# A change to a kernel

A Trainium2 kernel in raw Bass. Each change is traced through the code before it is run; then its result is given, and at the end why.

## The inputs

From the reference program:

~~~python
kernel_name = 'mk_xattn_ffn_d1_seqx_r4_0ca18f'
~~~

The reference program's inputs, by name, type and shape:

~~~text
x: float32 [16, 128, 1024]
ctx_4096: float32 [16, 128, 1024]
L0_xattn_Wq: float32 [512, 128]
L0_xattn_Wk: float32 [512, 128]
L0_xattn_Wv: float32 [512, 128]
L0_xattn_Wo: float32 [128, 512]
L0_xattn_bo: float32 [128]
L0_xattn_g: float32 [1, 128, 1]
L0_ffn_Wq: float32 [64, 1024]
L0_ffn_Wr: float32 [48, 64]
L0_ffn_aux_keys: float32 [256, 64]
L0_ffn_aux_values: float32 [256, 1024]
L0_ffn_Wvd: float32 [64, 1024]
L0_ffn_Wvu: float32 [1024, 64]
L0_ffn_Wu1: float32 [256, 1024]
L0_ffn_bu1: float32 [256]
L0_ffn_Wu2: float32 [1, 256]
L0_ffn_bu2: float32 [1]
L0_ffn_gate_w1: float32 []
L0_ffn_gate_bias: float32 []
L0_ffn_log_rel: float32 [256]
~~~

## The kernel

This version passes the check below. Parts that the changes do not touch are left out, as marked.

~~~python
import concourse.bass as bass
from concourse import mybir
from contextlib import ExitStack
F32 = mybir.dt.float32
F32R = mybir.dt.float32r
ALU = mybir.AluOpType
ACT = mybir.ActivationFunctionType
AX = mybir.AxisListType.X
P = 128
B = 16
C = 128
N = 1024
H, DH = 8, 64
HD = H * DH
T = HD // P
J = N // P
HALF = N // 2
# ... lines 18 to 23 stand in the diff
MOVED = 16 * QUAD * QUAD
BY_BLOCKS = (0, 1)
BY_PE = tuple(i for i in range(4) if i not in BY_BLOCKS)
OUT_ORDER = BY_PE + BY_BLOCKS
# ... lines 28 to 30 left out
BOT, RDIM, NSLOT, TOPK, VB = 64, 48, 256, 8, 64
UH = N // 4
UQ = UH + BOT
NEG = -3.0e38
TAU_LOW, TAU_HIGH, EARLY_EXIT = 0.5, 2.0, 0.05
def wait(engine, sem, value):
    if value > 0:
        engine.wait_ge(sem, value)
def place(h):
# ... lines 40 to 46 stand in the diff
    with ctx:
        def sb(name, shape, dt=F32, scope=ctx):
            return scope.enter_context(nc.sbuf_tensor(name, shape, dt))
        def sem(name):
            return ctx.enter_context(nc.semaphore(name))
        X = sb("x_all", [P, B, N])
        ident = sb("ident", [P, P])
        ones = sb("ones", [P, P])
        half_neg = sb("half_neg", [P, B])
        mv2 = sb("mv2", [P, B, 2])
        rstd2 = sb("rstd2", [P, B, 1])
        nb2 = sb("nb2", [P, B, 1])
        one_rstd2 = sb("one_rstd2", [P, B, 1])
# ... lines 60 to 62 left out
        qs_sb = sb("qs_sb", [P, 2, N])
        qt = sb("qt", [P, len(BY_BLOCKS), N])
        junk = sb("junk", [P, 4, C])
        mt_sb = sb("mt_sb", [P, 2, T, C])
# ... lines 67 to 74 stand in the diff
        nkm = sb("nkm", [P, T])
        ksum = sb("ksum", [P, 2, T])
        krec = sb("krec", [P, T])
        l2 = sb("l2", [P, J])
# ... lines 79 to 82 left out
        osum = sb("osum", [P, 2])
# ... lines 84 to 102 left out
        ekT = sb("ekT", [P, T, QUAD, J * BLK], scope=att)
        ctxT = sb("ctxT", [P, 2, J, C], scope=att)
        g_sb = sb("g_sb", [P, HD], scope=att)
# ... lines 106 to 111 stand in the diff
        WoT_in = stage[:, 3 * HD:4 * HD].rearrange("p (t c) -> p t c", t=T)
        stage2 = X[:, B - 4:, :].rearrange("p b n -> p (b n)")
        valuesT = stage2[:, 0:2 * N].rearrange("p (j s) -> p j s", j=J)
        WvdT = stage2[:, 2 * N:2 * N + HD].rearrange("p (j d) -> p j d", j=J)
        keysT = stage2[0:BOT, 2 * N + HD:2 * N + HD + NSLOT]
        WrT = stage2[0:BOT, 3 * N:3 * N + RDIM]
        Wr_in = stage2[0:RDIM, 3 * N + 64:3 * N + 64 + BOT]
# ... lines 119 to 133 stand in the diff
        gate_w = sb("gate_w", [P, 1], scope=ffn)
        gate_b = sb("gate_b", [P, 1], scope=ffn)
        half3 = sb("half3", [P, 3], scope=ffn)
        varh = sb("varh", [P, B], scope=ffn)
# ... lines 138 to 161 left out
        q_slot = ps("q_slot", [P, N])
        k_slot = ps("k_slot", [P, N])
        turn = ps("turn", [P, N])
        gm = ps("gm", [P, HALF])
        ob = ps("ob", [P, HALF])
        slot = [k_slot, q_slot]
# ... lines 168 to 190 stand in the diff
        ident_in = sem("ident_in")
        side_in = sem("side_in")
# ... lines 193 to 196 left out
        ctx_loaded = sem("ctx_loaded")
# ... lines 198 to 209 stand in the diff
        vv_copied = sem("vv_copied")
# ... lines 211 to 228 left out
        k_exp = sem("k_exp")
        k_T = sem("k_T")
        k_moved = [sem(f"k_moved{k}") for k in range(2)]
# ... lines 232 to 236 left out
        mt_copied = sem("mt_copied")
        mt_biased = sem("mt_biased")
        q_prod = sem("q_prod")
        q_max = sem("q_max")
        q_sub = sem("q_sub")
# ... lines 242 to 250 left out
        o_back = sem("o_back")
# ... lines 252 to 255 left out
        o_copied = sem("o_copied")
        bo_halved = sem("bo_halved")
        l2_sum = sem("l2_sum")
# ... lines 259 to 264 stand in the diff
        mv2_done = sem("mv2_done")
        ve2_done = sem("ve2_done")
        rstd2_done = sem("rstd2_done")
        mr2_done = sem("mr2_done")
        one_rstd2_done = sem("one_rstd2_done")
        nb2_done = sem("nb2_done")
        wuq_hi = sem("wuq_hi")
        wuq_lo = sem("wuq_lo")
        query_ones = sem("query_ones")
        half3_done = sem("half3_done")
        varh_step = sem("varh_step")
        logv_done = sem("logv_done")
# ... lines 277 to 285 stand in the diff
        units_biased = sem("units_biased")
        rows_copied = sem("rows_copied")
        rows_T = sem("rows_T")
        query_done = sem("query_done")
# ... lines 290 to 298 left out
        masked = sem("masked")
        outside_done = sem("outside_done")
        logits_ready = sem("logits_ready")
# ... lines 302 to 313 left out
        y_ready = sem("y_ready")
# ... lines 315 to 321 stand in the diff
            return MOVED * b - MOVED // 2 if b else 0
        @block.sync
        def _(sp):
            def load_ctx(b):
                wait(sp, ctx_hi_done, b)
                wait(sp, ctx_lo_done, b)
# ... lines 328 to 333 left out
            def move_k(b, half):
                sp.wait_ge(k_T, 4 * b + 2 * half + 2)
                wait(sp, g_prod, 2 * (b - 1) + half + 1)
                for q in range(QUAD):
                    for a in range(QUAD // 2 if b == 0 or (b, half) == (B - 1, 1) else QUAD):
                        sp.dma_start(ekT[q * BLK:(q + 1) * BLK, 2 * half:2 * half + 2, a, :],
                                     kt[a * BLK:(a + 1) * BLK, 2 * half:2 * half + 2,
                                        q * J * BLK:(q + 1) * J * BLK]).then_inc(k_moved[half], 16)
            def q_out(b):
                sp.wait_ge(q_blocks, 2 * b + 2)
# ... lines 344 to 353 stand in the diff
                for src, dst in ((Wu2_row.broadcast_to([P, UH]), Wu2[:, :]),
                                 (bu2_row.broadcast_to([P, 1]), bu2[:, :]),
                                 (gate_w_row.broadcast_to([P, 1]), gate_w[:, :]),
                                 (gate_b_row.broadcast_to([P, 1]), gate_b[:, :])):
                    sp.dma_start(dst, src).then_inc(ffn_in, 16)
                sp.dma_start(WvuT_in[:, :], WvuT_raw).then_inc(wvu_in, 16)
# ... lines 360 to 362 left out
            sp.dma_start(WqT_in, WqT_raw).then_inc(q_weights_in, 16)
            sp.dma_start(Wv_in, Wv_rows).then_inc(head_weights_in, 16)
            sp.dma_start(WoT_in, WoT_rows).then_inc(head_weights_in, 16)
            load_ctxT(0)
            load_ctx(1)
# ... lines 368 to 374 stand in the diff
                    load_x(b + 1)
                if 2 <= b < B:
# ... lines 377 to 382 stand in the diff
                    load_ctx(b + 2)
                if has(b):
# ... lines 385 to 390 stand in the diff
            parts = 0
            for b in range(B - BY_VECTOR, B):
                for cols in last_parts(b):
                    parts += 1
                    sp.wait_ge(y_last, parts)
                    sp.dma_start(out[b][:, cols], y_out[:, b % YB, cols]).then_inc(out_stored[b % YB], 16)
# ... lines 397 to 399 left out
        def _(pe):
# ... lines 401 to 449 left out
            def o_pair(b, n_out):
# ... lines 451 to 463 left out
                for n in range(2):
                    j = 2 * i + n
                    for t in range(T):
                        q = (by_blocks if i in BY_BLOCKS else by_pe)[:, t, n, :]
                        last = nc.tensor.matmul(ob[:, (j % 4) * C:(j % 4 + 1) * C], q, mt_sb[:, b % 2, t, :],
# ... lines 469 to 475 stand in the diff
                    else:
                        cols = turn[:, j * P:(j + 1) * P]
                    last = nc.tensor.transpose(cols, o_sb[:, b % 2, j, :], ident[:, :])
                last.then_inc(o_T, 1)
            def head_products():
                pe.wait_ge(head_weights_in, 16 * 2)
                for h in range(H):
                    r = DH * (h % 2)
                    last = nc.tensor.matmul(turn[:, place(h) * C:(place(h) + 1) * C], Wv_in[r:r + DH, h // 2, :],
                                            WoT_in[r:r + DH, h // 2, :], start=True, stop=True)
                last.then_inc(u_prod, 1)
            def value_products(s):
                pe.wait_ge(values_in, 16 * 2)
                for j in range(J):
                    last = nc.tensor.matmul(ob[:, s * VB:(s + 1) * VB], valuesT[:, j, s * P:(s + 1) * P],
                                            WvdT[:, j, :], start=(j == 0), stop=(j == J - 1))
                last.then_inc(vv_prod, 1)
            def router_product():
                pe.wait_ge(table_in, 16 * TABLES)
                nc.tensor.matmul(ob[0:RDIM, NSLOT:2 * NSLOT], WrT, keysT, start=True, stop=True).then_inc(rk_prod, 1)
            def score_product():
# ... lines 497 to 516 stand in the diff
                        last = nc.tensor.matmul(dst[:, 0:UQ], hT[a][:, k, j, :], WuqT[c][:, j, :],
# ... lines 518 to 565 stand in the diff
            def take_turn(user, b, i=0):
# ... lines 567 to 576 left out
            for b in range(PERIODS):
                p, o, e = b - 1, b - 2, b - 3
                for i in range(4):
# ... lines 580 to 613 left out
                    if b == 0 and i == 3:
# ... lines 615 to 623 stand in the diff
                hidden_step(b)
            def w_transpose(b, k):
                pe.wait_ge(w_done, b + 1)
                wait(pe, wT_copied, b)
                for s in range(NSLOT // P):
                    last = nc.tensor.transpose(w_psum[:, s * C:(s + 1) * C], w_sb[:, k, s * P:(s + 1) * P],
                                               ident[:, :])
# ... lines 631 to 636 stand in the diff
                                            stop=(s == NSLOT // P - 1))
# ... lines 638 to 645 stand in the diff
                    pe.wait_ge(y_last, b - 2 - (B - BY_VECTOR) + 1)
                for n in range(2):
                    cols = slice(n * HALF, (n + 1) * HALF)
                    nc.tensor.matmul(slot[k][:, cols], zT[:, k, :], WvuT_hi[:, cols], start=True, stop=False)
                    last = nc.tensor.matmul(slot[k][:, cols], zT[:, k, :], WvuT_lo[:, cols], start=False, stop=True)
                last.then_inc(f_prod, 1)
# ... lines 652 to 666 left out
        def _(act):
# ... lines 668 to 708 left out
            def move_last():
                act.wait_ge(k_T, 4 * B)
                act.wait_ge(g_prod, 2 * (B - 1))
                for q in range(QUAD):
                    for a in range(QUAD // 2, QUAD):
                        nc.scalar.dma_start(ekT[q * BLK:(q + 1) * BLK, 2:4, a, :],
                                            kt[a * BLK:(a + 1) * BLK, 2:4, q * J * BLK:(q + 1) * J * BLK]).then_inc(k_moved[1], 16)
            def o_copy(b, half):
                act.wait_ge(o_prod, 4 * b + 2 * (half + 1))
# ... lines 718 to 723 stand in the diff
                               ob[:, :].rearrange("p (j c) -> p j c", c=C)).then_inc(o_copied, 1)
            def o_square(b, half):
                act.wait_ge(o_copied, 2 * b + half + 1)
                wait(act, rn_pow, b)
                wait(act, l2_sum, 2 * b + half)
                first = 2 * OUT_ORDER[2 * half]
                for j in range(first, first + 4):
                    last = nc.scalar.activation(junk[:, j % 4, :], o_sb[:, b % 2, j, :], ACT.Square,
                                                accum_out=l2[:, j:j + 1])
# ... lines 733 to 742 stand in the diff
                wait(act, ve2_done, b)
                nc.scalar.activation(o_sb[:, b % 2, :, :].rearrange("p j c -> p (j c)"), X[:, b, :], ACT.Square,
                                     bias=nm2[:, b % 2:b % 2 + 1], accum_out=ssq[:, :]).then_inc(ssq_done, 1)
            def mt_scale(b):
                act.wait_ge(m_prod, b + 1)
                act.wait_ge(krec_done, b + 1)
                wait(act, o_prod, 4 * (b - 1))
# ... lines 750 to 764 stand in the diff
            def unit_sum(b, k):
                act.wait_ge(gelu_weighted, b + 1)
                nc.scalar.activation(units[:, k, :], units[:, k, :], ACT.Identity,
                                     accum_out=learned[:, b, :]).then_inc(learned_done, 1)
            def hidden_step(b):
                if b + 1 < B:
# ... lines 771 to 778 stand in the diff
                if 0 < b < B:
                    unit_sum(b - 1, (b - 1) % 2)
            for weights, raw, come, done in ((WkT, WkT_in, k_weights_in, k_weights),
                                             (WqT, WqT_in, q_weights_in, q_weights)):
                act.wait_ge(come, 16)
                nc.scalar.copy(weights[0][:, :], raw).then_inc(done, 1)
# ... lines 785 to 793 left out
            for b in range(PERIODS):
                p, o, e = b - 1, b - 2, b - 3
                for i in range(4):
# ... lines 797 to 811 left out
                    if has(qb) and qi in BY_PE:
# ... lines 813 to 820 stand in the diff
                        ctx_high(b + 1)
# ... lines 822 to 831 left out
                    if b == B and i == 2:
                        act.wait_ge(k_prod, 4 * B)
# ... lines 834 to 839 stand in the diff
                            x_high(b)
                    if b == 1 and i == 0:
                        act.wait_ge(u_prod, 1)
                        nc.scalar.mul(U[:, :, :].rearrange("p h c -> p (h c)"), turn[:, :],
                                      float(DH) ** -0.5).then_inc(u_done, 1)
# ... lines 845 to 854 left out
                    if b == 1 and i == 3:
                        act.wait_ge(b1_prod, 1)
                        nc.scalar.mul(scoreB[0:BOT, 0:NSLOT], ob[0:BOT, 0:NSLOT],
                                      float(RDIM) ** -0.5).then_inc(score_ready, 1)
                    if b == B and i == 1:
# ... lines 860 to 869 stand in the diff
                hidden_step(b)
            def softmax_exp(b, k):
                act.wait_ge(logits_ready, b + 1)
                wait(act, w_T, b - 1)
                nc.scalar.activation(w_sb[:, k, :], logits[:, k, :], ACT.Exp, bias=nlmax[:, k:k + 1],
                                     accum_out=wsum[:, b, :]).then_inc(w_done, 1)
# ... lines 876 to 908 left out
        def _(pool):
            def ctx_low(b):
                pool.wait_ge(ctx_hi_done, b + 1)
                nc.gpsimd.tensor_tensor(ctx_lo[:, b % 2, :], ctx_in[:, :], ctx_hi[:, b % 2, :].bitcast(F32),
                                        ALU.subtract).then_inc(ctx_lo_done, 1)
# ... lines 914 to 938 left out
            def norm_scale(b):
# ... lines 940 to 942 left out
                nc.gpsimd.tensor_tensor(rn[:, :], l2c[:, :], half_neg[:, 0:J], ALU.pow).then_inc(rn_pow, 1)
# ... lines 944 to 949 stand in the diff
                                        ALU.add).then_inc(x1_done, 1)
                nc.gpsimd.tensor_scalar(mv2[:, b, 0:1], osum[:, b % 2:b % 2 + 1], 1.0 / N, mv1[:, b, 0:1], ALU.mult,
                                        ALU.add).then_inc(mean2_done, 1)
# ... lines 953 to 956 left out
            def rstd2_pow(b):
# ... lines 958 to 961 left out
                nc.gpsimd.tensor_scalar(ve2[:, :], mv2[:, b, 1:2], LN_EPS, None, ALU.add).then_inc(ve2_done, 1)
                pool.wait_ge(ve2_done, b + 1)
                nc.gpsimd.tensor_tensor(rstd2[:, b, :], ve2[:, :], half_neg[:, 0:1], ALU.pow).then_inc(rstd2_done, 1)
                pool.wait_ge(rstd2_done, b + 1)
                nc.gpsimd.tensor_tensor(mr2[:, :], mv2[:, b, 0:1], rstd2[:, b, :], ALU.mult).then_inc(mr2_done, 1)
# ... lines 967 to 978 stand in the diff
            nc.gpsimd.memset(scoreB[BOT:P, :], 0.0).then_inc(score_zeros, 1)
            pool.wait_ge(score_zeros, 1)
            def move_k(half):
                pool.wait_ge(k_T, 2 * half + 2)
# ... lines 983 to 999 left out
            for b in range(PERIODS):
                p, o, e = b - 1, b - 2, b - 3
                for i in range(4):
                    if i == 0 and has(o):
                        mt_bias(o)
                    if i == 0 and 0 <= e - 1 < RESIDUAL_BY_VECTOR:
# ... lines 1006 to 1016 stand in the diff
                        rstd2_pow(e - 1)
                    if i == 3 and 0 <= e - 1 < RESIDUAL_BY_VECTOR:
# ... lines 1019 to 1032 stand in the diff
                pool.wait_ge(gate_done, 1)
# ... lines 1034 to 1040 stand in the diff
                                            ALU.subtract).then_inc(wvu_lo, 1)
# ... lines 1042 to 1051 left out
        def _(dve):
            V = nc.vector
# ... lines 1054 to 1100 left out
            def q_block_turn(b, i):
# ... lines 1102 to 1106 left out
                V.transpose(turned[:, n, :, :, :, :],
                            qs_sb[:, i % 2, :].rearrange("p (n t q x) -> p n t q x", n=2, t=T,
                                                         q=QUAD)).then_inc(q_blocks, 1)
# ... lines 1110 to 1117 stand in the diff
                for s in range(2):
                    V.bn_stats(st2[:, 6 * s:6 * s + 6], X[:, b, s * HALF:(s + 1) * HALF]).then_inc(stats2, 1)
                dve.wait_ge(stats2, 2 * (b - RESIDUAL_BY_VECTOR + 1))
                V.bn_aggr(mv2[:, b, :], st2[:, :]).then_inc(mv2_done, 1)
# ... lines 1122 to 1135 stand in the diff
            def unit_weights(b, k):
                dve.wait_ge(gelu_done, b + 1)
                V.tensor_tensor(units[:, k, :], units[:, k, :], Wu2[:, :], ALU.mult).then_inc(gelu_weighted, 1)
# ... lines 1139 to 1192 left out
            def finish(b, k):
                dve.wait_ge(oscale_done, b // 2 + 1)
                dve.wait_ge(f_prod, b + 1)
                dve.wait_ge(y_done, b + 1)
                wait(dve, out_stored[b % YB], 16 * (b // YB))
                for cols in last_parts(b):
# ... lines 1199 to 1206 stand in the diff
                    hT_low(b + 1, (b + 1) % 2)
# ... lines 1208 to 1215 stand in the diff
                if b == B:
# ... lines 1217 to 1223 left out
                if b == B:
                    logit_max(1)
# ... lines 1226 to 1235 stand in the diff
            weights_low(WkT, WkT_in, k_weights)
# ... lines 1237 to 1246 left out
            for b in range(PERIODS):
                p, o, e = b - 1, b - 2, b - 3
                for i in range(4):
# ... lines 1250 to 1272 left out
                        statistics(e - 1)
# ... lines 1274 to 1280 stand in the diff
                        V.tensor_tensor(WuqT[1][:, :, :], Wuq_in[:, :, :], WuqT[0][:, :, :].bitcast(F32),
                                        ALU.subtract).then_inc(wuq_lo, 1)
                    if early_step(b, i) >= 0:
                        hidden_step(early_step(b, i))
            statistics(B - 1)
            for n, src in enumerate((bu2, gate_w, gate_b)):
                last = V.tensor_scalar_mul(half3[:, n:n + 1], src[:, :], 0.5)
# ... lines 1288 to 1292 left out
            for b in range(EARLY, B + 1):
# ... lines 1294 to 1299 left out
                if b == EARLY + 5:
                    log_mean()
                hidden_step(b)
# ... lines 1303 to 1311 stand in the diff
                    top_mask(i)
# ... lines 1313 to 1331 left out
def layouts(a):
    import numpy as np
    def tiles(m):
        return m.reshape(-1, P, m.shape[1]).transpose(1, 0, 2)
# ... lines 1336 to 1343 stand in the diff
        "WkT_raw": a["L0_xattn_Wk"].T,
# ... lines 1345 to 1352 stand in the diff
        "keysT_raw": a["L0_ffn_aux_keys"].T,
        "WrT_raw": a["L0_ffn_Wr"].T,
# ... lines 1355 to 1372 left out
    attention_ffn_kernel(nc, out=out, **aps)
    r = run_bass_kernel_spmd(nc, [arrays], core_ids=[0])
    return r.results[0]["out"]
~~~

## The check

Each version is built for the chip and then run in the instruction-level simulator with its race detector on. The run must end, and the outputs must be finite and agree with the reference within bounds. A version can fail by a data race, a semaphore race, a deadlock, NaN or inf, wrong values, a read of memory that it has not written, or a refusal by the build. The simulator fills memory that was never written with NaN and refuses most reads of bytes that still belong to an earlier tile. The race detector takes semaphore waits and drains, with what follows from them, as order. Queue order serves between TensorE's matmuls and transposes, except in the row-tile case below; on another engine it does not order a compute instruction's write after an earlier compute instruction's read, whatever the distance. It also counts as data races, when nothing orders them, two engines on one PSUM bank and 32-partition quadrant, reads included; two matmuls from different row tiles of one tiling mode into one bank and quadrant; and two Pool instructions in which different Q7 cores both read or both write the same 16 partitions, the cores being counted from each operand's start partition. A wait on an engine's compute instruction covers its earlier compute instructions. Most reads of SBUF or PSUM bytes last written under another tensor's name are refused, padding included.

## Change 1, to the kernel above

~~~diff
--- before.py
+++ after.py
@@ -18,6 +18,7 @@
 PAIR = 2 * H
 EARLY = 8
 YB = 4
+HX = 3
 BY_VECTOR = 4
 BLK = 32
 QUAD = P // BLK
@@ -40,7 +41,7 @@
     return (h % 2) * (H // 2) + h // 2
 def turned_by_pe(b, i):
     return len(BY_PE) * b + sum(t <= i for t in BY_PE)
-def attention_ffn_kernel(nc, x, ctx_rows, ctx_cols, WqT_raw, WkT_raw, Wv_rows, WoT_rows, bo_row, g_col, Wuq_cols,
+def attention_ffn_kernel(nc, x, x_cols, ctx_rows, ctx_cols, WqT_raw, WkT_raw, Wv_rows, WoT_rows, bo_row, g_row, Wuq_cols,
                          Wvd_cols, values_cols, WvuT_raw, keysT_raw, WrT_raw, Wr_raw, bu1_row, Wu2_row, bu2_row,
                          gate_w_row, gate_b_row, log_rel_row, identity, out):
     ctx = ExitStack()
@@ -67,8 +68,7 @@
         o_sb = sb("o_sb", [P, 2, J, C])
         xn = sb("xn", [P, N])
         bo_bc = sb("bo_bc", [P, C])
-        g_in = sb("g_in", [P, 1])
-        gs = sb("gs", [P, 1])
+        g_bc = sb("g_bc", [P, C])
         qm = sb("qm", [P, PAIR])
         qsum = sb("qsum", [P, PAIR])
         qrec = sb("qrec", [P, 2, PAIR])
@@ -106,6 +106,7 @@
         U = sb("U", [P, H, C], scope=att)
         att.close()
         q_turned = nc.dram_tensor("q_turned", (2, P, QUAD, T * P), F32, kind="Internal").ap()
+        o_turned = nc.dram_tensor("o_turned", (B, P, N), F32, kind="Internal").ap()
         stage = q_hd[:, :, :].rearrange("p t n -> p (t n)")
         WqT_in, WkT_in = stage[:, 0:HD], stage[:, HD:2 * HD]
         Wv_in = stage[:, 2 * HD:3 * HD].rearrange("p (t c) -> p t c", t=T)
@@ -119,15 +120,17 @@
         rkT = stage2[0:RDIM, 3 * N + 256:3 * N + 256 + NSLOT]
         ffn = ExitStack()
         Wuq_in = sb("Wuq_in", [P, J, UQ], scope=ffn)
+        raw = Wuq_in[:, :, :].rearrange("p j u -> p (j u)")
+        WvuT_in, colsum = raw[:, 0:N], raw[:, N:N + UQ]
+        shift = raw[:, N + UQ:N + 3 * UQ].rearrange("p (k u) -> p k u", k=2)
+        bu1, Wu2 = raw[:, N + 3 * UQ:N + 4 * UQ], raw[:, N + 4 * UQ:N + 4 * UQ + UH]
         WuqT = [sb(f"WuqT{s}", [P, J, UQ], F32R, ffn) for s in ("_hi", "_lo")]
-        q_rows = sb("q_rows", [P, B, P], scope=ffn)
-        hbuf = sb("hbuf", [P, 2, N], scope=ffn)
-        bu1 = sb("bu1", [P, UH], scope=ffn)
+        hx = sb("hx", [P, HX, N], scope=ffn)
+        ho = sb("ho", [P, 2, N], scope=ffn)
+        q_rows = sb("q_rows", [P, 2, P], scope=ffn)
         hT = [sb(f"hT{s}", [P, 2, J, C], F32R, ffn) for s in ("_hi", "_lo")]
-        Wu2 = sb("Wu2", [P, UH], scope=ffn)
         units = sb("units", [P, 2, UH], scope=ffn)
         query = sb("query", [P, B, C], scope=ffn)
-        WvuT_in = sb("WvuT_in", [P, N], scope=ffn)
         WvuT_hi = sb("WvuT_hi", [P, N], F32R, ffn)
         WvuT_lo = sb("WvuT_lo", [P, N], F32R, ffn)
         bu2 = sb("bu2", [P, 1], scope=ffn)
@@ -168,23 +171,20 @@
         def k_psum(b, i):
             return q_slot if b == 0 and i % 2 else k_slot
         def unit_psum(b):
-            return gm if b < EARLY else turn[:, b % 2 * HALF:(b % 2 + 1) * HALF]
+            return k_slot[:, b % 2 * HALF:(b % 2 + 1) * HALF]
         def early_step(b, i):
             return 4 * (b - B - 1) + i
         small = [gm[:, :], ob[:, :]]
         w_psum = turn[:, 0:NSLOT]
         z_psum = turn[:, HALF:HALF + C]
         def score_psum(b):
-            return k_slot[:, b * HALF:(b + 1) * HALF] if b < 2 else small[b % 2]
+            return turn[:, b * HALF:(b + 1) * HALF] if b < 2 else small[b % 2]
         def query_psum(b):
-            return q_slot[:, b % 2 * HALF:b % 2 * HALF + P] if b >= B - 2 else small[b % 2][:, 0:P]
-        def queries(b):
-            if b == B:
-                return range(B - 2, B)
-            return range(2 * (b - EARLY - 1), 2 * (b - EARLY))
+            return q_slot[:, b % 2 * HALF:b % 2 * HALF + P]
         def last_parts(b):
             return [slice(0, HALF), slice(HALF, N)] if b == B - 1 else [slice(0, N)]
-        logtotal_psum = gm[:, HALF - 1:HALF]
+        logtotal_psum = q_slot[:, HALF - 1:HALF]
+        colsum_psum = k_slot[:, HALF:HALF + UQ]
         k_weights_in = sem("k_weights_in")
         q_weights_in = sem("q_weights_in")
         head_weights_in = sem("head_weights_in")
@@ -198,12 +198,13 @@
         ctxT_in = [sem(f"ctxT_in{k}") for k in range(2)]
         wuq_in = sem("wuq_in")
         ffn_in = sem("ffn_in")
+        bu1_in = sem("bu1_in")
         wvu_in = sem("wvu_in")
         out_stored = [sem(f"out_stored{k}") for k in range(YB)]
         consts = sem("consts")
         k_weights = sem("k_weights")
         q_weights = sem("q_weights")
-        gs_done = sem("gs_done")
+        g_scaled = sem("g_scaled")
         u_prod = sem("u_prod")
         u_done = sem("u_done")
         vv_prod = sem("vv_prod")
@@ -259,6 +260,8 @@
         l2_clamped = sem("l2_clamped")
         rn_pow = sem("rn_pow")
         o_scaled = sem("o_scaled")
+        o_final = sem("o_final")
+        o_stored = [sem(f"o_stored{k}") for k in range(2)]
         o_T = sem("o_T")
         x1_done = sem("x1_done")
         stats2 = sem("stats2")
@@ -277,9 +280,15 @@
         logsum_done = sem("logsum_done")
         logtotal = sem("logtotal")
         normv_step = sem("normv_step")
-        h_done = sem("h_done")
+        hx_in = [sem(f"hx_in{k}") for k in range(HX)]
+        ho_in = [sem(f"ho_in{k}") for k in range(2)]
+        h_added = sem("h_added")
+        colsum_prod = sem("colsum_prod")
+        colsum_done = sem("colsum_done")
+        shift_scaled = sem("shift_scaled")
+        shift_done = sem("shift_done")
+        bu1_ready = sem("bu1_ready")
         y_done = sem("y_done")
-        h_T = sem("h_T")
         hT_hi_done = sem("hT_hi_done")
         hT_lo_done = sem("hT_lo_done")
         units_prod = sem("units_prod")
@@ -315,7 +324,7 @@
         y_last = sem("y_last")
         block = ctx.enter_context(nc.Block())
         PERIODS = B + 3
-        TABLES, FFN_DMAS = 3, 5
+        TABLES, FFN_DMAS = 3, 4
         def has(b):
             return 0 <= b < B
         def moved(b):
@@ -344,10 +353,19 @@
                 wait(sp, q_back, 16 * QUAD * (b - 1))
                 sp.dma_start(q_turned[b % 2].rearrange("p q x -> p (q x)"),
                              qt[:, :, :].rearrange("p i x -> p (i x)")).then_inc(q_written, 16)
+            def load_hx(n):
+                wait(sp, hT_lo_done, n - HX + 1)
+                sp.dma_start(hx[:, n % HX, :], x_cols[n]).then_inc(hx_in[n % HX], 16)
+            def load_ho(n):
+                wait(sp, h_added, n - 1)
+                sp.wait_ge(o_stored[n % 2], 16 * (n // 2 + 1))
+                sp.dma_start(ho[:, n % 2, :], o_turned[n]).then_inc(ho_in[n % 2], 16)
             def ffn_tables():
-                for half in range(2):
-                    sp.wait_ge(k_moved[half], moved(B))
-                sp.dma_start(bu1[:, :], bu1_row.broadcast_to([P, UH])).then_inc(ffn_in, 16)
+                sp.wait_ge(wuq_lo, 1)
+                sp.dma_start(bu1[:, 0:UH], bu1_row.broadcast_to([P, UH])).then_inc(bu1_in, 16)
+                sp.wait_ge(q_prod, 4 * B)
+                load_ho(1)
+                load_hx(2)
                 sp.wait_ge(q_prod, 4 * B)
                 sp.wait_ge(g_prod, 2 * B)
                 sp.wait_ge(m_prod, B)
@@ -368,7 +386,7 @@
             load_x(1)
             sp.dma_start(ident[:, :], identity).then_inc(ident_in, 16)
             sp.dma_start(bo_bc[:, :], bo_row.broadcast_to([P, C])).then_inc(side_in, 16)
-            sp.dma_start(g_in[:, :], g_col).then_inc(side_in, 16)
+            sp.dma_start(g_bc[:, :], g_row.broadcast_to([P, C])).then_inc(side_in, 16)
             load_ctxT(1)
             for b in range(B + 1):
                 if 2 <= b + 1 < B:
@@ -377,6 +395,12 @@
                     load_ctxT(b)
                 if has(b):
                     move_k(b, 0)
+                if b == B:
+                    for half in range(2):
+                        sp.wait_ge(k_moved[half], moved(B))
+                    load_hx(0)
+                    load_ho(0)
+                    load_hx(1)
                 if has(b - 1):
                     q_out(b - 1)
                 if 2 <= b + 2 < B:
@@ -385,6 +409,10 @@
                     move_k(b, 1)
                 if b == B:
                     ffn_tables()
+            for n in range(2, B):
+                if n > 2:
+                    load_hx(n)
+                load_ho(n)
             for b in range(B - BY_VECTOR):
                 sp.wait_ge(y_ready, b + 1)
                 sp.dma_start(out[b], y_out[:, b % YB, :]).then_inc(out_stored[b % YB], 16)
@@ -469,7 +497,7 @@
                                                 start=(t == 0), stop=(t == T - 1))
                 last.then_inc(o_prod, 1)
             def o_turn(b):
-                pe.wait_ge(o_scaled, b + 1)
+                pe.wait_ge(o_final, b + 1)
                 for j in range(J):
                     if j // 2 in BY_BLOCKS:
                         cols = turn[:, 0:QUAD * P].rearrange("p (m a x) -> p a m x", m=QUAD, a=QUAD)[:, j, :, :]
@@ -497,20 +525,22 @@
                 pe.wait_ge(vv_copied, 1)
                 pe.wait_ge(rk_copied, 1)
                 nc.tensor.matmul(ob[0:BOT, 0:NSLOT], Wr_in, rkT, start=True, stop=True).then_inc(b1_prod, 1)
-            def h_transpose(b, k):
-                pe.wait_ge(h_done, b + 1)
-                wait(pe, hT_hi_done, b - 1)
-                wait(pe, hT_lo_done, b - 1)
-                for j in range(J):
-                    last = nc.tensor.transpose(slot[k][:, j * P:(j + 1) * P], hbuf[:, k, j * P:(j + 1) * P],
-                                               ident[:, :])
-                last.then_inc(h_T, 1)
+            def column_sums():
+                pe.wait_ge(k_exp, 4 * B)
+                pe.wait_ge(wuq_hi, 1)
+                pe.wait_ge(wuq_lo, 1)
+                for c in range(2):
+                    for j in range(J):
+                        last = nc.tensor.matmul(colsum_psum, ones[:, :].bitcast(F32R), WuqT[c][:, j, :],
+                                                start=(c == 0 and j == 0), stop=(c == 1 and j == J - 1))
+                last.then_inc(colsum_prod, 1)
             def hidden_products(b, k):
                 pe.wait_ge(hT_hi_done, b + 1)
                 pe.wait_ge(hT_lo_done, b + 1)
-                before = b if b < EARLY else b - 1
-                wait(pe, units_biased, before)
-                wait(pe, rows_copied, before)
+                if b == 1:
+                    pe.wait_ge(colsum_done, 1)
+                wait(pe, units_biased, b - 1)
+                wait(pe, rows_copied, b - 1)
                 dst = unit_psum(b)
                 for j in range(J):
                     for n, (a, c) in enumerate(((0, 0), (1, 0), (0, 1))):
@@ -518,48 +548,35 @@
                                                 start=(j == 0 and n == 0), stop=(j == J - 1 and n == 2))
                 last.then_inc(units_prod, 1)
             def query_transpose(b, k):
-                pe.wait_ge(rows_copied, max(b, EARLY - 1) + 1)
+                if b == 0:
+                    pe.wait_ge(q_sub, 4 * B)
+                    pe.wait_ge(query_ones, 1)
+                pe.wait_ge(rows_copied, b + 1)
                 wait(pe, query_done, b - 1)
-                nc.tensor.transpose(query_psum(b), q_rows[:, b, :], ident[:, :]).then_inc(rows_T, 1)
+                nc.tensor.transpose(query_psum(b), q_rows[:, k, :], ident[:, :]).then_inc(rows_T, 1)
             def score(b):
                 pe.wait_ge(query_done, b + 1)
                 if b >= 4:
                     pe.wait_ge(masked, b - 1)
                 nc.tensor.matmul(score_psum(b), query[:, b, :], scoreB[:, :], start=True, stop=True).then_inc(scores, 1)
             def hidden_step(b):
-                if b + 1 < B:
-                    if b == 0:
-                        pe.wait_ge(q_sub, 4 * B)
-                    h_transpose(b + 1, (b + 1) % 2)
+                if b == 0:
+                    column_sums()
                 if b == EARLY + 5:
                     pe.wait_ge(logsum_done, 1)
-                    pe.wait_ge(query_done, 2 * (b - EARLY - 1))
                     nc.tensor.matmul(logtotal_psum, ones[:, :], logsum[:, :], start=True, stop=True).then_inc(logtotal, 1)
                 if b < B:
-                    if b == 0:
-                        pe.wait_ge(mt_copied, B)
-                        pe.wait_ge(wuq_hi, 1)
-                        pe.wait_ge(wuq_lo, 1)
-                    if b == EARLY:
-                        pe.wait_ge(x1_done, B)
-                    if b < B - 1:
-                        hidden_products(b, b % 2)
-                if b > EARLY:
-                    if b == EARLY + 1:
-                        pe.wait_ge(units_biased, EARLY)
-                        pe.wait_ge(o_copied, 2 * B)
-                        pe.wait_ge(query_ones, 1)
-                    if b == EARLY + 5:
-                        pe.wait_ge(normv_step, 1)
-                    for n in queries(b):
-                        query_transpose(n, n % 2)
+                    hidden_products(b, b % 2)
+                if b > 0:
+                    query_transpose(b - 1, (b - 1) % 2)
                 if b == B - 2:
                     pe.wait_ge(log_rel_in, 16 * 2)
+                    pe.wait_ge(x1_done, B)
                     for n in range(2):
                         score(n)
                 if b == B - 1:
-                    hidden_products(b, b % 2)
-                    pe.wait_ge(query_done, B - 2)
+                    pe.wait_ge(mt_copied, B)
+                    pe.wait_ge(o_copied, 2 * B)
                     for n in range(2, 4):
                         score(n)
             used = []
@@ -615,9 +632,6 @@
                         head_products()
                     if b == 1 and i == 2:
                         score_product()
-                    if b == B and i == 3:
-                        pe.wait_ge(k_exp, 4 * B)
-                        h_transpose(0, 0)
                     if early_step(b, i) >= 0 and (b > B + 1 or i == 0):
                         hidden_step(early_step(b, i))
             for b in range(EARLY, B + 1):
@@ -631,6 +645,8 @@
                 last.then_inc(w_T, 1)
             def z_product(b, k):
                 pe.wait_ge(wT_copied, b + 1)
+                if b == 0:
+                    pe.wait_ge(masked, 2)
                 wait(pe, z_split, b)
                 for s in range(NSLOT // P):
                     last = nc.tensor.matmul(z_psum, VV[:, s, :], wT[:, k, s, :], start=(s == 0),
@@ -638,8 +654,8 @@
                 last.then_inc(z_prod, 1)
             def f_product(b, k):
                 pe.wait_ge(z_split, b + 1)
-                if b == 0:
-                    pe.wait_ge(logits_ready, 2)
+                if b == 1:
+                    pe.wait_ge(normv_step, 1)
                 if b - 2 < B - BY_VECTOR:
                     wait(pe, f_scaled, b - 1)
                 else:
@@ -718,6 +734,7 @@
                 wait(act, x1_done, b - 1)
                 if half == 0:
                     wait(act, ssq_done, min(b - 1, RESIDUAL_BY_VECTOR))
+                    wait(act, o_stored[b % 2], 16 * (b // 2))
                 wait(act, l2_sum, 2 * b)
                 first = 2 * OUT_ORDER[2 * half]
                 nc.scalar.copy(o_sb[:, b % 2, first:first + 4, :],
@@ -733,10 +750,14 @@
                 last.then_inc(l2_sum, 1)
             def o_scale(b):
                 act.wait_ge(o_T, b + 1)
-                act.wait_ge(gs_done, 1)
+                act.wait_ge(o_stored[b % 2], 16 * (b // 2 + 1))
                 wait(act, nm2_done, b - 1)
                 nc.scalar.activation(o_sb[:, b % 2, :, :].rearrange("p j c -> p (j c)"), turn[:, :], ACT.Copy,
-                                     scale=gs[:, :], accum_out=osum[:, b % 2:b % 2 + 1]).then_inc(o_back, 1)
+                                     accum_out=osum[:, b % 2:b % 2 + 1]).then_inc(o_back, 1)
+            def o_store(b):
+                act.wait_ge(o_final, b + 1)
+                nc.scalar.dma_start(o_turned[b], o_sb[:, b % 2, :, :].rearrange("p j c -> p (j c)")).then_inc(
+                    o_stored[b % 2], 16)
             def square_sum(b):
                 act.wait_ge(x1_done, b + 1)
                 act.wait_ge(nm2_done, b + 1)
@@ -750,15 +771,15 @@
                 for t in range(T):
                     last = nc.scalar.mul(mt_sb[:, b % 2, t, :], gm[:, t * C:(t + 1) * C], krec[:, t:t + 1])
                 last.then_inc(mt_copied, 1)
-            def h_scale(b, k):
+            def hidden_sum(b):
                 act.wait_ge(nb2_done, b + 1)
-                wait(act, h_T, b - 1)
-                nc.scalar.activation(hbuf[:, k, :], X[:, b, :], ACT.Identity, bias=nb2[:, b, :],
-                                     scale=rstd2[:, b, :]).then_inc(h_done, 1)
+                act.wait_ge(one_rstd2_done, b + 1)
+                nc.scalar.activation(X[:, b, :], X[:, b, :], ACT.Identity, bias=nb2[:, b, :],
+                                     scale=one_rstd2[:, b, :]).then_inc(y_done, 1)
             def hT_high(b, k):
-                act.wait_ge(h_T, b + 1)
+                act.wait_ge(h_added, b + 1)
                 wait(act, units_prod, b - 1)
-                nc.scalar.copy(hT[0][:, k, :, :], slot[k][:, :].rearrange("p (j c) -> p j c", j=J)).then_inc(hT_hi_done, 1)
+                nc.scalar.copy(hT[0][:, k, :, :], hx[:, b % HX, :].rearrange("p (j c) -> p j c", j=J)).then_inc(hT_hi_done, 1)
             def unit_gelu(b, k):
                 act.wait_ge(units_biased, b + 1)
                 nc.scalar.activation(units[:, k, :], units[:, k, :], ACT.Gelu_apprx_tanh).then_inc(gelu_done, 1)
@@ -771,8 +792,8 @@
                     hT_high(b + 1, (b + 1) % 2)
                 if has(b - 1):
                     unit_gelu(b - 1, (b - 1) % 2)
-                if b + 2 < B:
-                    h_scale(b + 2, b % 2)
+                if has(b):
+                    hidden_sum(b)
                 if b == EARLY + 3:
                     act.wait_ge(varh_step, 2)
                     nc.scalar.activation(logv[:, :], varh[:, :], ACT.Ln, bias=ones[:, 0:1]).then_inc(logv_done, 1)
@@ -813,8 +834,6 @@
                         q_copy(qb, qi)
                     if b == B and i == 0:
                         move_last()
-                    if b == B + 1 and i == 0:
-                        h_scale(1, 1)
                     if 0 < b < B:
                         k_exponential(b, i)
                     if i == 1 and 0 < b and has(b + 1):
@@ -834,6 +853,8 @@
                         act.wait_ge(wuq_in, 16)
                         nc.scalar.copy(WuqT[0][:, :, :], Wuq_in[:, :, :]).then_inc(wuq_hi, 1)
                     if i == 2:
+                        if has(e):
+                            o_store(e)
                         if has(p):
                             g_copy(p)
                         if 0 < b < B:
@@ -860,10 +881,9 @@
                         act.wait_ge(k_prod, 4 * B)
                         act.wait_ge(ctx_lo_done, B)
                         nc.scalar.dma_start(Wuq_in[:, :, :], Wuq_cols).then_inc(wuq_in, 16)
-                    if b == B and i == 3:
-                        for half in range(2):
-                            act.wait_ge(k_moved[half], moved(B))
-                        h_scale(0, 0)
+                    if early_step(b, i) == 0:
+                        act.wait_ge(colsum_prod, 1)
+                        nc.scalar.copy(colsum[:, :], colsum_psum).then_inc(colsum_done, 1)
                     if early_step(b, i) >= 0:
                         hidden_step(early_step(b, i))
             for b in range(EARLY, B + 1):
@@ -944,6 +964,10 @@
                 pool.wait_ge(rn_pow, b + 1)
                 nc.gpsimd.tensor_tensor(o_sb[:, b % 2, :, :], o_sb[:, b % 2, :, :],
                                         rn[:, :].unsqueeze(2).broadcast_to([P, J, C]), ALU.mult).then_inc(o_scaled, 1)
+                pool.wait_ge(o_scaled, b + 1)
+                pool.wait_ge(g_scaled, 1)
+                nc.gpsimd.tensor_tensor(o_sb[:, b % 2, :, :], o_sb[:, b % 2, :, :],
+                                        g_bc[:, :].unsqueeze(1).broadcast_to([P, J, C]), ALU.mult).then_inc(o_final, 1)
             def residual(b):
                 pool.wait_ge(o_back, b + 1)
                 nc.gpsimd.tensor_tensor(X[:, b, :], X[:, b, :], o_sb[:, b % 2, :, :].rearrange("p j c -> p (j c)"),
@@ -967,12 +991,20 @@
                 pool.wait_ge(mr2_done, b + 1)
                 nc.gpsimd.tensor_scalar(nb2[:, b, :], mr2[:, :], -1.0, None, ALU.mult).then_inc(nb2_done, 1)
                 nc.gpsimd.tensor_scalar(one_rstd2[:, b, :], rstd2[:, b, :], 1.0, None, ALU.add).then_inc(one_rstd2_done, 1)
-            def hidden_sum(b):
-                pool.wait_ge(h_done, b + 1)
+            def h_add(b):
+                pool.wait_ge(hx_in[b % HX], 16 * (b // HX + 1))
+                pool.wait_ge(ho_in[b % 2], 16 * (b // 2 + 1))
+                nc.gpsimd.tensor_tensor(hx[:, b % HX, :], hx[:, b % HX, :], ho[:, b % 2, :], ALU.add).then_inc(h_added, 1)
+            def unit_shift(b):
+                if b == 0:
+                    pool.wait_ge(colsum_done, 1)
+                    pool.wait_ge(bu1_ready, 1)
+                    pool.wait_ge(bu1_in, 16)
                 pool.wait_ge(nb2_done, b + 1)
-                pool.wait_ge(one_rstd2_done, b + 1)
-                nc.gpsimd.tensor_scalar(X[:, b, :], X[:, b, :], one_rstd2[:, b, :], nb2[:, b, :], ALU.mult,
-                                        ALU.add).then_inc(y_done, 1)
+                wait(pool, rows_copied, b - 1)
+                nc.gpsimd.tensor_scalar(shift[:, b % 2, :], colsum[:, :], nb2[:, b, :], None, ALU.mult).then_inc(shift_scaled, 1)
+                pool.wait_ge(shift_scaled, b + 1)
+                nc.gpsimd.tensor_tensor(shift[:, b % 2, :], shift[:, b % 2, :], bu1[:, :], ALU.add).then_inc(shift_done, 1)
             nc.gpsimd.memset(half_neg[:, :], -0.5).then_inc(consts, 1)
             nc.gpsimd.memset(ones[:, :], 1.0).then_inc(consts, 1)
             pool.wait_ge(consts, 2)
@@ -1006,11 +1038,11 @@
                         residual(e - 1)
                     if i == 3 and 0 < b < B:
                         x_low(b)
-                    if early_step(b, i) == 0:
-                        hidden_sum(0)
                     qb, qi = (p, i - 1) if i else (o, 3)
                     if has(qb):
                         q_scale(qb, qi)
+                    if i == 2 and b > 0 and has(b + 1):
+                        ctx_low(b + 1)
                     if i == 0 and 0 < b < B:
                         rstd_pow(b)
                     if i == 2 and has(e - 1) and e - 1 >= RESIDUAL_BY_VECTOR:
@@ -1019,14 +1051,18 @@
                         rstd2_pow(e - 1)
                     if i == 1 and has(e):
                         norm_scale(e)
-                    if i == 1 and b > 0 and has(b + 1):
-                        ctx_low(b + 1)
                     if b == B and i == 3:
                         for half in range(2):
                             pool.wait_ge(k_moved[half], moved(B))
+                        h_add(0)
+                    if early_step(b, i) == 0:
+                        pool.wait_ge(q_prod, 4 * B)
                         nc.gpsimd.memset(q_rows[:, :, BOT:P], 1.0).then_inc(query_ones, 1)
-                    if early_step(b, i) > 0:
-                        hidden_sum(early_step(b, i))
+                        pool.wait_ge(wuq_lo, 1)
+                        nc.gpsimd.memset(bu1[:, UH:UQ], 0.0).then_inc(bu1_ready, 1)
+                    if early_step(b, i) >= 0:
+                        h_add(early_step(b, i) + 1)
+                        unit_shift(early_step(b, i))
             rstd2_pow(B - 1)
             def output_scale(b):
                 pool.wait_ge(wrec_done, b // 2 + 1)
@@ -1034,7 +1070,9 @@
                 nc.gpsimd.tensor_tensor(oscale[:, b:b + 2, :], wrec[:, b:b + 2, :], gate[:, b:b + 2, :],
                                         ALU.mult).then_inc(oscale_done, 1)
             for b in range(EARLY, B):
-                hidden_sum(b)
+                if b + 1 < B:
+                    h_add(b + 1)
+                unit_shift(b)
                 if b == EARLY + 2:
                     pool.wait_ge(wvu_hi, 1)
                     nc.gpsimd.tensor_tensor(WvuT_lo[:, :], WvuT_in[:, :], WvuT_hi[:, :].bitcast(F32),
@@ -1110,8 +1148,7 @@
             def residual(b):
                 dve.wait_ge(o_T, b + 1)
                 dve.wait_ge(x1_done, b)
-                V.scalar_tensor_tensor(X[:, b, :], turn[:, :], gs[:, :], X[:, b, :], ALU.mult,
-                                       ALU.add).then_inc(x1_done, 1)
+                V.tensor_tensor(X[:, b, :], turn[:, :], X[:, b, :], ALU.add).then_inc(x1_done, 1)
             def statistics(b):
                 dve.wait_ge(x1_done, b + 1)
                 wait(dve, mv2_done, b)
@@ -1122,14 +1159,19 @@
             def hT_low(b, k):
                 dve.wait_ge(hT_hi_done, b + 1)
                 wait(dve, units_prod, b - 1)
-                V.tensor_tensor(hT[1][:, k, :, :], slot[k][:, :].rearrange("p (j c) -> p j c", j=J),
+                V.tensor_tensor(hT[1][:, k, :, :], hx[:, b % HX, :].rearrange("p (j c) -> p j c", j=J),
                                 hT[0][:, k, :, :].bitcast(F32), ALU.subtract).then_inc(hT_lo_done, 1)
             def unit_bias(b, k):
                 dve.wait_ge(units_prod, b + 1)
+                dve.wait_ge(shift_done, b + 1)
+                dve.wait_ge(rstd2_done, b + 1)
                 wait(dve, learned_done, b - 1)
-                V.tensor_tensor(units[:, k, :], unit_psum(b)[:, 0:UH], bu1[:, :], ALU.add).then_inc(units_biased, 1)
-            def query_rows(b):
-                V.tensor_copy(q_rows[:, b, 0:BOT], unit_psum(b)[:, UH:UQ]).then_inc(rows_copied, 1)
+                V.scalar_tensor_tensor(units[:, k, :], unit_psum(b)[:, 0:UH], rstd2[:, b, :], shift[:, k, 0:UH],
+                                       ALU.mult, ALU.add).then_inc(units_biased, 1)
+            def query_rows(b, k):
+                wait(dve, rows_T, b - 1)
+                V.scalar_tensor_tensor(q_rows[:, k, 0:BOT], unit_psum(b)[:, UH:UQ], rstd2[:, b, :], shift[:, k, UH:UQ],
+                                       ALU.mult, ALU.add).then_inc(rows_copied, 1)
             def query_copy(b, k):
                 dve.wait_ge(rows_T, b + 1)
                 V.tensor_copy(query[:, b, :], query_psum(b)).then_inc(query_done, 1)
@@ -1199,8 +1241,9 @@
                     V.scalar_tensor_tensor(y_out[:, b % YB, cols], slot[k][:, cols], oscale[:, b, :], X[:, b, cols],
                                            ALU.mult, ALU.add).then_inc(y_last, 1)
             def hidden_step(b):
+                if b == 1:
+                    dve.wait_ge(ffn_in, 16 * FFN_DMAS)
                 if b == 0:
-                    dve.wait_ge(ffn_in, 16 * FFN_DMAS)
                     for half in range(2):
                         dve.wait_ge(k_moved[half], moved(B))
                 if b + 1 < B:
@@ -1208,8 +1251,6 @@
                 if b == B - 1:
                     top_max(0)
                     top_replace(0)
-                    for n in queries(b):
-                        query_copy(n, n % 2)
                     top_mask(0)
                     top_max(1)
                     top_logits(0)
@@ -1226,10 +1267,9 @@
                     top_max(2)
                 if b < B:
                     unit_bias(b, b % 2)
-                    query_rows(b)
-                if EARLY < b < B - 1:
-                    for n in queries(b):
-                        query_copy(n, n % 2)
+                    query_rows(b, b % 2)
+                if has(b - 1):
+                    query_copy(b - 1, (b - 1) % 2)
             def weights_low(weights, raw, done):
                 dve.wait_ge(done, 1)
                 V.tensor_tensor(weights[1][:, :], raw, weights[0][:, :].bitcast(F32), ALU.subtract).then_inc(done, 1)
@@ -1274,7 +1314,7 @@
                     if b == 0 and i == 3:
                         dve.wait_ge(side_in, 16 * 2)
                         V.tensor_scalar_mul(bo_bc[:, :], bo_bc[:, :], 0.5).then_inc(bo_halved, 1)
-                        V.tensor_scalar_mul(gs[:, :], g_in[:, :], float(C) ** 0.5).then_inc(gs_done, 1)
+                        V.tensor_scalar_mul(g_bc[:, :], g_bc[:, :], float(C) ** 0.5).then_inc(g_scaled, 1)
                     if b == B and i == 2:
                         dve.wait_ge(k_T, 4 * B)
                         dve.wait_ge(wuq_hi, 1)
@@ -1303,9 +1343,6 @@
             for i in range(2, B + 3):
                 if i < B:
                     top_replace(i)
-                if i == 2:
-                    for n in queries(B):
-                        query_copy(n, n % 2)
                 if has(i - 3):
                     z_low(i - 3, (i - 3) % 2)
                 if i < B:
@@ -1336,8 +1373,12 @@
     def row(name):
         return a[name].reshape(1, -1)
     ctx = a["ctx_4096"]
+    n = np.arange(N).reshape(J, QUAD, BLK)
+    blocks = 2 * len(BY_BLOCKS)
+    order = np.concatenate([n[:blocks].reshape(QUAD, blocks, BLK).transpose(1, 0, 2).reshape(-1), n[blocks:].reshape(-1)])
     return {
         "x": a["x"],
+        "x_cols": a["x"][:, :, order].reshape(B, C, J, P).transpose(0, 3, 2, 1).reshape(B, P, J * C),
         "ctx_rows": ctx,
         "ctx_cols": ctx.reshape(B, C, QUAD, J, BLK).transpose(0, 2, 4, 3, 1).reshape(B, P, J, C),
         "WqT_raw": a["L0_xattn_Wq"].T,
@@ -1345,8 +1386,8 @@
         "Wv_rows": tiles(a["L0_xattn_Wv"]),
         "WoT_rows": tiles(a["L0_xattn_Wo"].T),
         "bo_row": row("L0_xattn_bo"),
-        "g_col": a["L0_xattn_g"].reshape(C, 1),
-        "Wuq_cols": tiles(np.concatenate([a["L0_ffn_Wu1"].T, a["L0_ffn_Wq"].T], axis=1)),
+        "g_row": row("L0_xattn_g"),
+        "Wuq_cols": tiles(np.concatenate([a["L0_ffn_Wu1"].T, a["L0_ffn_Wq"].T], axis=1)[order]),
         "Wvd_cols": tiles(a["L0_ffn_Wvd"].T),
         "values_cols": tiles(a["L0_ffn_aux_values"].T),
         "WvuT_raw": np.concatenate([a["L0_ffn_Wvu"].T] * 2, axis=0),
~~~

### Trace

1. The hunks in order.
- Constants and arguments: HX = 3; adds x_cols; g_col becomes g_row.
- Buffers: g_in and gs become g_bc [P,128]. o_turned is added in DRAM. WvuT_in, colsum, shift, bu1 and Wu2 become views of Wuq_in. hx (3 slots) and ho (2 slots) replace hbuf. q_rows shrinks to 2 slots.
- PSUM: units go to k_slot halves, scores 0 and 1 to turn, all queries and logtotal to q_slot, and colsum to k_slot's second half.
- Semaphores: g_scaled, o_final, o_stored, hx_in, ho_in, h_added, colsum_*, shift_* and bu1_* are added. gs_done, h_done and h_T go.
- SP: load_hx, load_ho, reordered tables.
- PE: column_sums replaces h_transpose; queries are transposed one per step; waits are removed or moved.
- ACT: o_store, a plain o_scale, hidden_sum, the colsum copy.
- Pool: g multiply, h_add, unit_shift, ctx_low moved to i == 2.
- DVE: residual without gs, unit_bias and query_rows with rstd2 and shift, per-step query_copy.
- Host: column order, x_cols, g_row.

2. Views of Wuq_in: J*UQ = 8*320 = 2560 floats. WvuT_in takes 0:1024, colsum 1024:1344, shift 1344:1984, bu1 1984:2304 and Wu2 2304:2560, so the fit is exact. The SP loads follow `sp.wait_ge(wuq_lo, 1)`. The colsum copy follows colsum_prod, and PE had waited for wuq_hi and wuq_lo. The memset of bu1[:, 256:320] follows wuq_lo and is disjoint from the DMA's 0:256. unit_shift waits for bu1_in, bu1_ready and colsum_done. All names belong to one tensor.

3. hx ring: load_hx(3) waits for hT_lo_done >= 1, so slot 0 is released by step 0's low part, which itself followed the high part. load_hx(15) waits for 13. In h_add(15), hx_in[0] must be 16*6; loads 0,3,6,9,12,15 give six. ho: load_ho(2) waits for h_added >= 1, and load_ho(15) for 14, with o_stored[1] at 128 after eight stores. These counts agree.

4. Does anything overwrite o_sb during o_store? o_copy(b) at half 0 waits for o_stored[b%2] >= 16*(b//2): 0 for b = 0, 16 for b = 2, 112 for b = 15. o_scale(b) waits for 16*(b//2+1), which includes its own store. square_sum's ssq count is capped at RESIDUAL_BY_VECTOR, so it belongs to the blocks that took o_scale. That hazard is ordered.

5. Could step 0 deadlock? At (17,0) Pool runs h_add(1), needing ho(1), which SP loads after q_prod reaches 64. unit_shift(0) then needs colsum_done, hence ACT's copy after PE's column_sums, whose waits are k_exp 64 and the two wuq semaphores. PE next needs hT_lo_done 1, which comes from h_add(0) at (16,3). DVE's unit_bias(0) needs units_prod 1 and shift_done 1. The printed waits form no cycle.

6. k_slot banks: colsum uses columns 512:832, unit 0 the other bank. unit 1 shares colsum's bank, and `pe.wait_ge(colsum_done, 1)` at b == 1 precedes it. Unit 2 waits for units_biased and rows_copied >= 1, so unit 0 has been read. f_product(0) comes after query_transpose(15), which waits for rows_copied 16. Closed.

7. turn, gm and ob: scores 0 and 1 follow x1_done 16. Scores 2 and 3 follow mt_copied and o_copied. z_product(0), in turn's second bank, waits for masked 2, so score 1 has been read.

8. q_slot: the first query transpose waits for q_sub 64. Query b uses columns (b%2)*512 to +128. Even queries therefore lie in q_slot's first bank. `logtotal_psum = q_slot[:, HALF - 1:HALF]` is column 511, also in the first bank, on all partitions. The question is what separates logtotal's reader from the neighbouring even queries 10 and 12.

9. Before logtotal: PE at step 12 transposes query 11 after query_done >= 10, which leaves copy 10 uncovered. PE at step 13 waits for logsum_done and then writes logtotal. The producer of logsum is in left-out lines. If it is a DVE instruction after step 11, it covers copy 10. This side is not decided by the printed lines.

10. After logtotal, in PE's hidden_step(13): hidden_products(13) waits for hT_hi_done and hT_lo_done 14, and units_biased and rows_copied 12. Then query_transpose(12) waits for rows_copied 13 and query_done 11, and writes q_slot[:, 0:128]. DVE's hidden_step(12) supplies hT_lo_done 14 and rows_copied 13; ACT supplies the high part. query_done 11 is DVE's step 11.

11. The logtotal reader: the mean is formed from logtotal in the normv chain, signalled by normv_step. DVE calls `log_mean()` at b == EARLY + 5 = 13, immediately before its hidden_step(13). Every DVE increment used in step 10 comes from step 12 or earlier, so none covers that read. The removed block contained `if b == EARLY + 5: pe.wait_ge(normv_step, 1)` before the transposes. The new wait on normv_step is only in f_product(1), long afterwards.

12. Could disjoint columns excuse the overlap? The Trainium skill's page on PSUM says two engines must be separated by bank and 32-partition quadrant, whatever the columns. The transpose writes all four quadrants of the bank holding column 511. PE can run ahead, because the units of step 13 depend on DVE only through step 12. The time spent on 24 hidden matmuls is not a semaphore ordering. query_transpose(13) would wait for rows_copied 14, but it follows query 12 and uses the other bank.

13. Remaining places. The host order permutes x and the weight rows alike, and colsum is unaffected by order. The affine identity rstd*(W h) + nb*colsum + bu1 is right, and bu1's query part is zero. The ones operand bitcast to F32R is 4 bytes wide. Whether the builder demands a rounded producer is unstated, so that is a lesser risk.

14. The forecast: the best-supported fault is the unordered logtotal read against PE's query 12 transpose in q_slot's first bank. It should be reported as a race before the run's values are judged. The uncertainty is the left-out body of log_mean and the F32R bitcast.

Verdict before the run: it fails with a data race (chance of passing: 16 in 100).

### Result

The version failed with a data race.

~~~text
PsumBankConflict: PSUM bank conflict (core 0): PE WRITE(q_slot) and the earlier DVE READ(q_slot) both use PSUM bank 0, partitions 0-31, and nothing orders them: the earlier instruction is DVE instruction #571 and engine PE is only synchronized with DVE instructions through #569.
Prior Instruction I-8616 : DVE TensorScalarPtr wait:S[logtotal]>=1 out=[dt.float32@logmean_set:[[1, 128], [1, 1]]] in=[dt.float32@q_slot_set+511:[[1024, 128], [1, 1]], 0.00048828125, 0.000001] op0=AluOpType.mult reverse0=False op1=AluOpType.add reverse1=False apply_transpose=False is_tensor_scalar_addr=False is_scalar_tensor_tensor=False is_tensor_tensor_scan=False negate_second_output=False  update:S[normv_step]++1
Current Instruction I-3949 :  PE Matmult wait:S[query_done]>=11 out=[dt.float32@q_slot_set:[[1024, 128], [1, 128]]] in=[dt.float32@ident_set:[[128, 128], [1, 128]], dt.float32@q_rows_set:[[256, 128], [1, 128]]] start_tensor_calc=True stop_tensor_calc=True is_transpose=True tile_size=(128, 128) tile_position=(0, 0)  update:S[rows_T]++1
~~~

## Trying a fix

Steps 10 to 12 found it. DVE #571 reads `q_slot` column 511 and updates `normv_step`. PE's transpose, held by `query_done` >= 11, is query 12. Its order reaches only DVE #569. The removed wait must return before that transpose; the one in `f_product` is too late.

~~~diff
--- before.py
+++ after.py
@@ -568,4 +568,6 @@
                 if b < B:
                     hidden_products(b, b % 2)
+                if b == EARLY + 5:
+                    pe.wait_ge(normv_step, 1)
                 if b > 0:
                     query_transpose(b - 1, (b - 1) % 2)
~~~

The DVE read updates `normv_step` itself, so the new wait orders it before query 12 and every later write to that bank. No cycle arises: `log_mean` precedes DVE's step 13 and needs `logtotal`, which PE has already issued. The logtotal write passed the detector before this message, which supports step 9's likely cover of copy 10. The tail after query 12 has not been checked yet, nor have the output values, so a hidden second fault is the main risk. Chance of passing: 80 in 100.

The patched version passed the check.

The run confirms that the restored wait closes the race and that nothing behind it fails the check; the patched version was not run on a chip. The patch cures the fault. Its cost is an overlap: PE's query 12 transpose, and all PE work after it, now waits for the DVE read, while the change's layout stays. The `normv_step` wait in `f_product` is now redundant and could go; no run tested that.

## Why change 1 failed

The rule comes from the check and from the Trainium skill's PSUM page: two engines are kept apart by bank and quadrant, not by columns. Before the change, logtotal sat in `gm` beside the even queries up to 12, and `pe.wait_ge(normv_step, 1)` stood before the step-13 transposes. That page says a TensorE write meeting a VectorE read raises PSUM_COLLISION and can corrupt the read, so a chip is harmed if the two overlap in time; not run.

The trace in hindsight. The forecast was right, and steps 10 to 12 decided it. Step 9 left open whether copy 10 precedes the logtotal write, because logsum's producer is left out; the patched version passed with no wait added there, so left-out lines likely cover it. Step 11 rested on the left-out body of `log_mean`, and the message confirms both the read of column 511 and the `normv_step` increment. Step 13's doubt about the F32R bitcast of ones is settled for this check: the patched version leaves that operand alone and passed. Step 4's remark on ssq rests on left-out lines.

To carry over. When a small PSUM result moves to another bank and a block holding its reader's wait is deleted, list every later PE write to that bank in the quadrants that the reader touches, whatever its columns, and find a semaphore wait, or an order that follows from waits or drains, that puts the read first.
